# Decoder layer: quantised attention, long convolution filters and routed expert feed-forward

A Trainium2 kernel in raw Bass, and a series of changes to it. Each change is traced through the code, then its result is given.

The kernel runs one decoder layer over 8 batches of 256 tokens: attention with quantised weights and activations, 32 long convolution filters, and a feed-forward part with 8 routed experts and a shared one. Each engine has its own instruction stream, and every dependency between engines is a semaphore count, such as `x2Tb_copied` per tile or `sh_added` per shared result. Matmul results go through the eight banks of `ps`, which the phases reuse, and the scalar and vector engines evacuate them. The feed-forward part first handles tiles in four groups of `GT` = 4 (normalisation, routing, shared expert), then in eight rounds of two for the experts. The sync engine stores finished rows from the two slots of `orow`.

## The inputs

The reference program's inputs, by name, type and shape:

~~~text
x: float32 [8, 256, 512]
fside_S2_0: float32 [256]
ctx_2048: float32 [8, 256, 512]
L0_attn_w_qkv: float32 [1536, 512]
L0_attn_w_proj: float32 [512, 512]
L0_xattn_k: float32 [32, 512]
L0_ffn_gate: float32 [8, 512]
L0_ffn_expert_bias: float32 [8]
L0_ffn_w1: float32 [8, 256, 512]
L0_ffn_w2: float32 [8, 512, 256]
L0_ffn_w3: float32 [8, 256, 512]
L0_ffn_shared_w1: float32 [256, 512]
L0_ffn_shared_w2: float32 [512, 256]
L0_ffn_shared_w3: float32 [256, 512]
~~~

## The kernel

This version passes the check below. Parts that the changes do not touch are left out, as marked.

~~~python
from contextlib import ExitStack
import concourse.bass as bass
from concourse import mybir
from concourse.alu_op_type import AluOpType as ALU
F32 = mybir.dt.float32
BF16 = mybir.dt.bfloat16
U32 = mybir.dt.uint32
ACT = mybir.ActivationFunctionType
AX = mybir.AxisListType
P = 128
B, N, D = 8, 256, 512
HEADS, DH = 16, 32
SCALE = float(DH) ** -0.5
MASKED = -9.0e15 / SCALE
FH, FI = 32, 8
E_N, HID = 8, 256
TOK = B * N
TILES = TOK // P
TB = N // P
C = D // P
HG, G = 4, 4
MAGIC = 1.5 * 2.0 ** 23
LN_EPS = 1e-5
CLIP_EPS = 1e-5
CB = C * B
GT = 4
KB = 1024
def ds(i, n):
    return bass.ds(i, n)
class Steps:
    def __init__(self, engine, sem, per):
        self.engine, self.sem, self.per = engine, sem, per
    def begin(self, round_):
        self.base, self.k = round_ * self.per, 0
    def done(self, instruction):
        instruction.then_inc(self.sem, 1)
        self.k += 1
    def wait(self, apart=None):
        self.engine.wait_ge(self.sem, self.base + self.k)
        if apart is not None:
            self.engine.sem_inc(apart, 1)
    def end(self):
        assert self.k == self.per, (self.k, self.per)
def decoder_layer(nc, x, skip, ctx_t, wqkv_t, wproj_t, kpad, gate_t, ebias, w13_t, w2_t, sw13_t, sw2_t, out):
    stack = ExitStack()
    with stack:
        base = -(-nc.sbuf_base // 128) * 128
        def at(name, kb, shape, dt):
            return nc.alloc_sbuf_tensor_at(name, shape, dt, offset=base + int(kb * KB))
        def sem(name):
            return stack.enter_context(nc.semaphore(name))
# ... lines 52 to 81 left out
        def tiny(n):
            taken[0] += n
            assert taken[0] <= 192
            return small[:, taken[0] - n:taken[0]]
# ... lines 86 to 127 left out
        toep_dram = nc.dram_tensor("toep_dram", (FH, P, D), F32, kind="Internal").ap()
        ps = stack.enter_context(nc.psum_tensor("ps", [P, 8, 512], F32))
        def bank(i):
            return ps[:, i, :]
        def bank_bf(i):
            return ps[:, i, :].bitcast(BF16)
# ... lines 134 to 168 left out
        def filter_cols(buf, h):
            return buf[:, :, :].rearrange("p c (b t) -> p (c b) t", b=B)[:, :, ds(h * FI, FI)]
        def chunk_cols(buf, c, h):
            return buf[:, c, :].rearrange("p (b t) -> p b t", b=B)[:, :, ds(h * FI, FI)]
        def over_j(a):
            return a.unsqueeze(3).to_broadcast([P, a.shape[1], FI, FI])
        def over_i(a):
            return a.unsqueeze(2).to_broadcast([P, a.shape[1], FI, FI])
        block = stack.enter_context(nc.Block())
        @block.sync
        def _(sp):
            sp.dma_start(wstage[:, :, :], wqkv_t.rearrange("(c p) o -> p c o", p=P)).then_inc(w_in, 16)
            xv = x.rearrange("(t p) d -> p t d", p=P)
            sp.dma_start(x1[:, 0:TB, :], xv[:, 0:TB, :]).then_inc(x_first, 16)
            sp.dma_start(pstage[:, :, :], wproj_t.rearrange("(c p) o -> p c o", p=P)).then_inc(p_in, 16)
            sp.dma_start(x1[:, TB:TILES, :], xv[:, TB:TILES, :]).then_inc(x_rest, 16)
            sp.dma_start(ctxT[:, :, :], ctx_t.rearrange("(c p) t -> p c t", p=P)).then_inc(ctx_in, 16)
            sp.dma_start(skipb[:, :], bass.AP(skip.tensor, skip.offset, [[0, P], [1, FH * FI]])).then_inc(skip_in, 16)
            row = D + P - 1
            sp.dma_start(toep_dram, bass.AP(kpad.tensor, kpad.offset + P - 1,
                                            [[row, FH], [-1, P], [1, D]])).then_inc(toep_made, 16)
            sp.wait_ge(toep_made, 16)
            sp.wait_ge(pv_done, B * HEADS)
            for q in range(2):
                sp.dma_start(toep[:, q, :, :], toep_dram[4 * q:4 * q + 4].rearrange("h m f -> m h f")).then_inc(
                    toep_in[q], 16)
            with sp.Fori(1, FH // 8) as r:
                for q in range(2):
                    sp.wait_ge(filtered, r * 8 + 4 * q - 4)
                    sp.dma_start(toep[:, q, :, :], toep_dram[ds(r * 8 + 4 * q, 4)].rearrange(
                        "h m f -> m h f")).then_inc(toep_in[q], 16)
            sp.wait_ge(kv_dve, 2 * FH)
            sp.wait_ge(kv_pool, 2 * FH)
            sp.wait_ge(skprod_ready, FH)
            sp.dma_start(sw13[:, :, :], sw13_t.rearrange("(c p) o -> p c o", p=P)).then_inc(sw_in, 16)
            sp.dma_start(sw2[:, :, :], sw2_t.rearrange("(c p) o -> p c o", p=P)).then_inc(sw_in, 16)
            sp.dma_start(gate[:, :, :], gate_t.rearrange("(c p) e -> p c e", p=P)).then_inc(gate_in, 16)
            sp.dma_start(biasb[:, :], bass.AP(ebias.tensor, ebias.offset, [[0, P], [1, E_N]])).then_inc(gate_in, 16)
            ov = out.rearrange("(t p) d -> p t d", p=P)
            with sp.Fori(0, TILES // 2) as r:
                for s in range(2):
                    sp.wait_ge(out_ready, r * 2 + s + 1)
                    sp.dma_start(ov[:, ds(r * 2 + s, 1), :], orow[:, s:s + 1, :]).then_inc(stored, 16)
            sp.wait_ge(stored, 16 * TILES)
        @block.gpsimd
        def _(pool):
            nc.gpsimd.memset(ident[:, :], 0.0).then_inc(const_step, 1)
            nc.gpsimd.memset(mask[:, :], 0.0).then_inc(const_step, 1)
            nc.gpsimd.memset(ones[:, :], 1.0).then_inc(const_step, 1)
            nc.gpsimd.memset(half, -0.5).then_inc(const_step, 1)
            pool.wait_ge(const_step, 4)
            nc.gpsimd.affine_select(out=ident[:, :], in_=ident[:, :], compare_op=ALU.not_equal, fill=1.0,
                                    base=0, pattern=[[-1, P]], channel_multiplier=1).then_inc(const_step, 1)
            nc.gpsimd.affine_select(out=mask[:, :], in_=mask[:, :], compare_op=ALU.is_ge, fill=MASKED,
                                    base=0, pattern=[[-1, P]], channel_multiplier=1).then_inc(const_step, 1)
            pool.wait_ge(const_step, 6)
            nc.gpsimd.tensor_copy(identb[:, :], ident[:, :]).then_inc(consts_ready, 1)
            with pool.Fori(0, B) as b:
                pool.wait_ge(var_ready, b + 1)
                nc.gpsimd.tensor_tensor(rstd, vare, half.to_broadcast([P, TB]), ALU.pow).then_inc(rstd_ready, 1)
                pool.wait_ge(xn_ready, b + 1)
                nc.gpsimd.tensor_copy(x1[:, ds(b * TB, TB), :], xn[:, :, :]).then_inc(x1_stored, 1)
            pool.wait_ge(x1T_ready, B * TB)
            for e in range(E_N):
                pool.dma_start(w13[:, e, :, :], w13_t[e].rearrange("(c p) o -> p c o", p=P)).then_inc(w13_in, 16)
            pool.wait_ge(ctx_in, 16)
            pool.wait_ge(x1T_copied, B * TB)
            pool.wait_ge(skip_in, 16)
            def filter_step(h, s, reused):
                if reused:
                    pool.wait_ge(filtered, h - 1)
                    pool.sem_inc(pool_waited, 1)
                for mc in (2, 3):
                    nc.gpsimd.tensor_tensor(
                        kv[:, s, mc, :].rearrange("p (b i j) -> p b i j", b=B, i=FI),
                        over_j(chunk_cols(x1T, mc, h)), over_i(chunk_cols(ctxT, mc, h)),
                        ALU.mult).then_inc(kv_pool, 1)
                nc.gpsimd.tensor_tensor(t1[:, :, :], filter_cols(x1T, h), filter_cols(ctxT, h),
                                        ALU.mult).then_inc(skstep, 1)
                pool.wait_ge(skstep, h * 2 + 1)
                nc.gpsimd.tensor_tensor(t2[:, :, :], t1[:, :, :],
                                        skipb[:, ds(h * FI, FI)].unsqueeze(1).to_broadcast([P, CB, FI]),
                                        ALU.mult).then_inc(skprod_ready, 1)
                pool.wait_ge(wskip_ready, h + 1)
                pool.sem_inc(pool_waited, 1)
                nc.gpsimd.tensor_tensor(t3[:, :, :], filter_cols(ctxT, h),
                                        wskip[:, :].unsqueeze(2).to_broadcast([P, CB, FI]),
                                        ALU.mult).then_inc(skstep, 1)
                pool.wait_ge(skstep, h * 2 + 2)
                pool.wait_ge(red_ready, h + 1)
                pool.sem_inc(pool_waited, 1)
                nc.gpsimd.tensor_tensor(filter_cols(convT, h), red[:, s, :, :], t3[:, :, :],
                                        ALU.add).then_inc(conv_ready, 1)
            filter_step(0, 0, False)
            filter_step(1, 1, False)
            with pool.Fori(1, FH // 2) as r:
                for s in range(2):
                    filter_step(r * 2 + s, s, True)
            pool.wait_ge(filtered, FH)
            for e in range(E_N):
                pool.dma_start(w2[:, e, :, :], w2_t[e].rearrange("(c p) o -> p c o", p=P)).then_inc(w2_in, 16)
            nc.gpsimd.iota(iota8[:, :], pattern=[[1, E_N]], base=0, channel_multiplier=0,
                           allow_small_or_imprecise_dtypes=True).then_inc(iota_ready, 1)
            pool.wait_ge(conv_ready, FH)
            with pool.Fori(0, TILES // GT) as g:
                for i in range(GT):
                    nc.gpsimd.tensor_copy(stg[:, i, :, :], convT[:, :, ds(g * (GT * P) + i * P, P)]).then_inc(staged, 1)
                for i in range(GT):
                    pool.wait_ge(cvar_ready, g * GT + i + 1)
                    nc.gpsimd.tensor_tensor(crstd, cvare, half, ALU.pow).then_inc(crstd_ready, 1)
            with pool.Fori(0, TILES) as t:
                pool.wait_ge(yvar_ready, t + 1)
                nc.gpsimd.tensor_tensor(yrstd, yvare, half, ALU.pow).then_inc(yrstd_ready, 1)
        @block.scalar
        def _(act):
            act.wait_ge(w_in, 16)
            for c in range(C):
                if c > 0:
                    act.wait_ge(wabs_done, c)
                nc.scalar.activation(ps[:, 0:3, :], wstage[:, c, :].rearrange("p (s o) -> p s o", s=3), ACT.Abs,
                                     accum_out=wsum[:, c:c + 1]).then_inc(wabs_done, 1)
            act.wait_ge(p_in, 16)
            for c in range(C):
                if c > 0:
                    act.wait_ge(wabs_done, C + c)
                nc.scalar.activation(ps[:, 4, :], pstage[:, c, :], ACT.Abs,
                                     accum_out=wsum[:, C + c:C + c + 1]).then_inc(wabs_done, 1)
            act.wait_ge(wrounded, 1)
            nc.scalar.activation(wqkv[:, :, :], wstage[:, :, :], ACT.Copy, bias=-MAGIC).then_inc(wq_ready, 1)
            act.wait_ge(wrounded, 2)
            nc.scalar.activation(wproj[:, :, :], pstage[:, :, :], ACT.Copy, bias=-MAGIC).then_inc(wq_ready, 1)
            def front_copies(i, first):
                act.wait_ge(xqT_ready, i + 1)
                nc.scalar.activation(xqT[:, :, :], bank_bf(W0).rearrange("p (c n) -> p c n", c=C),
                                     ACT.Copy).then_inc(xqT_copied, 1)
                act.wait_ge(rs_ready, i + 1)
                if not first:
                    act.wait_ge(qk_scaled, i * HG)
                nc.scalar.activation(rowscale[:, :], bank(W1)[:, 0:N], ACT.Copy).then_inc(rs_copied, 1)
            def values(i):
                for t in range(TB):
                    act.wait_ge(v_ready, i * TB + t + 1)
                    nc.scalar.activation(vS[:, t, :], bank(W0 + t), ACT.Copy,
                                         scale=xinv[:, t:t + 1]).then_inc(v_scaled, 1)
            def exps(b, hg, first):
                for pair in range(2):
                    act.wait_ge(negmax_ready, b * 8 + hg * 2 + pair + 1)
                    if pair == 0 and (hg >= 2 or not first):
                        act.wait_ge(pT_ready, b * HEADS + hg * G - 4)
                    if hg == 0 and pair == 0 and not first:
                        act.wait_ge(rowsum_used, b)
                    for k in range(2):
                        g = pair * 2 + k
                        head = hg * G + g
                        for t in range(TB):
                            lo, hi = (0, P) if t == 0 else (P, 3 * P)
                            o = (hg % 2) * 8 + g * 2 + t
                            last = nc.scalar.activation(
                                probs[:, hg % 2, g, lo:hi], ps[:, g, lo:hi], ACT.Exp, scale=SCALE,
                                bias=negmax[:, o:o + 1],
                                accum_out=rowsum[:, t * HEADS + head:t * HEADS + head + 1])
                    last.then_inc(probs_ready, 1)
            def pT_copies(b, hg):
                for g in range(G - 1):
                    act.wait_ge(pT_ready, b * HEADS + hg * G + g + 1)
                    nc.scalar.activation(probsT[:, g, :], bank(W0 + g % 2)[:, 0:3 * P],
                                         ACT.Copy).then_inc(pT_copied_act, 1)
            def oqT_copies(j):
                for t in range(TB):
                    act.wait_ge(oqT_ready, j * TB + t + 1)
                    nc.scalar.activation(oqT[:, :, t * P:(t + 1) * P],
                                         bank_bf(W0 + t)[:, 0:D].rearrange("p (c n) -> p c n", c=C),
                                         ACT.Copy).then_inc(oqT_copied, 1)
            def x1T_copies(j):
                for t in range(TB):
                    act.wait_ge(x1T_ready, j * TB + t + 1)
                    nc.scalar.activation(x1T[:, :, ds(j * N + t * P, P)],
                                         bank(W0 + t).rearrange("p (c n) -> p c n", c=C),
                                         ACT.Copy).then_inc(x1T_copied, 1)
# ... lines 348 to 371 left out
            x1T_copies(B - 1)
            act.wait_ge(conv_ready, FH)
            with act.Fori(0, TILES // GT) as g:
                for i in range(GT):
                    act.wait_ge(x2T_ready, g * GT + i + 1)
                    src = bank(1).rearrange("p (c n) -> p c n", c=C)
                    nc.scalar.activation(x2T[:, :, i * P:(i + 1) * P], src, ACT.Copy).then_inc(x2T_copied, 1)
                    nc.scalar.activation(x2Tb[:, :, ds(g * (GT * P) + i * P, P)], src,
                                         ACT.Copy).then_inc(x2Tb_copied, 1)
                act.wait_ge(logits_ready, g + 1)
                nc.scalar.activation(scores, bank(2)[:, 0:GT * E_N], ACT.Sigmoid).then_inc(gates_ready, 1)
                act.wait_ge(sh_ready, g + 1)
                nc.scalar.activation(sig[:, :, :], ps[:, 3:5, :], ACT.Sigmoid).then_inc(sh_sig, 1)
            def silus(t, e):
                act.wait_ge(up_ready, t * E_N + e + 1)
                nc.scalar.activation(silu[:, e % 2, :], bank(e % 2)[:, 0:HID], ACT.Silu,
                                     scale=route[:, ds(t * E_N + e, 1)]).then_inc(silu_ready, 1)
            def hT_copy(t, e):
                act.wait_ge(hT_ready, t * E_N + e + 1)
                nc.scalar.activation(hT[:, e % 2, :, :], bank_bf(2 + e % 2)[:, 0:2 * P].rearrange(
                    "p (c n) -> p c n", c=2), ACT.Copy).then_inc(hT_copied, 1)
            act.wait_ge(route_ready, TILES // GT)
            with act.Fori(0, TILES // 2) as r:
                for s in range(2):
# ... lines 396 to 402 left out
        def _(dve):
            ws = Steps(dve, wstep, 7)
            ws.begin(0)
            dve.wait_ge(wabs_done, 2 * C)
            ws.done(nc.vector.reduce_sum(wtot, wsum.rearrange("p (w c) -> p w c", w=2), axis=AX.X))
            dve.wait_ge(wtot_ready, 1)
            ws.done(nc.vector.tensor_scalar(wmean[:, 0:1], bank(5)[:, 0:1], 1.0 / (3 * D * D), CLIP_EPS,
                                            ALU.mult, ALU.max))
            ws.done(nc.vector.tensor_scalar(wmean[:, 1:2], bank(5)[:, 1:2], 1.0 / (D * D), CLIP_EPS,
                                            ALU.mult, ALU.max))
            ws.wait()
            ws.done(nc.vector.reciprocal(wrecip, wmean))
            ws.done(nc.vector.tensor_scalar(wm127, wmean, 1.0 / 127.0, None, ALU.mult))
            ws.wait()
            for n, st in enumerate((wstage, pstage)):
                ws.done(nc.vector.tensor_scalar(st[:, :, :], st[:, :, :], wrecip[:, n:n + 1], MAGIC,
# ... lines 419 to 424 left out
            def quantise(src, amax, sc, inv, wcol, qf, q, st, ready):
                st.done(nc.vector.reduce_max(amax, src, axis=AX.X, apply_absolute_value=True))
                st.wait()
                st.done(nc.vector.tensor_scalar(amax, amax, CLIP_EPS, None, ALU.max))
                st.wait()
                st.done(nc.vector.reciprocal(sc, amax))
                st.done(nc.vector.tensor_scalar(inv, amax, wm127[:, wcol:wcol + 1], None, ALU.mult))
                st.wait()
                st.done(nc.vector.tensor_scalar(sc, sc, 127.0, None, ALU.mult))
                st.wait()
                for t in range(TB):
                    st.done(nc.vector.tensor_scalar(qf[:, t, :], src[:, t, :], sc[:, t:t + 1], MAGIC,
                                                    ALU.mult, ALU.add))
                st.wait()
                nc.vector.tensor_scalar(q[:, :, :], qf[:, :, :], MAGIC, 127.0, ALU.subtract,
                                        ALU.min).then_inc(ready, 1)
            fs = Steps(dve, fstep, 7)
            def front_quant(i, first):
                if first:
                    dve.wait_ge(x_first, 16)
                else:
                    dve.wait_ge(x_rest, 16)
                    dve.wait_ge(v_scaled, i * TB)
                fs.begin(i)
                quantise(x1[:, ds(i * TB, TB), :], xamax, xs, xinv, 0, xqf, xq, fs, xq_ready)
                fs.end()
            def front_diag(i):
                for t in range(TB):
                    last = nc.vector.tensor_scalar(diag[:, t, :], ident[:, :], xinv[:, t:t + 1], None, ALU.mult)
                last.then_inc(diag_ready, 1)
            def front_qk(i):
                dve.wait_ge(rs_copied, i + 1)
                for j in range(HG):
                    dve.wait_ge(qk_ready, i * HG + j + 1)
                    nc.vector.tensor_tensor(qkT[:, j, :, :], bank(W0 + j % 2).rearrange("p (s n) -> p s n", s=2),
                                            rowscale[:, :].unsqueeze(1).to_broadcast([P, 2, N]),
                                            ALU.mult).then_inc(qk_scaled, 1)
            ms = Steps(dve, mstep, 3)
            def maxima(b, hg):
                for pair in range(2):
                    u = b * 8 + hg * 2 + pair
                    heads = slice(pair * 2, pair * 2 + 2)
                    dve.wait_ge(scores_ready, u + 1)
                    ms.begin(u)
                    both = ps[:, heads, 0:4 * P].rearrange("p g (t n) -> p g t n", t=2)[:, :, :, 0:P]
                    ms.done(nc.vector.tensor_tensor(both, both, mask[:, :].unsqueeze(1).unsqueeze(1).to_broadcast(
                        [P, 2, TB, P]), ALU.add))
                    ms.wait()
                    for t in range(TB):
                        lo, hi = (0, P) if t == 0 else (P, 3 * P)
                        ms.done(nc.vector.reduce_max(maxneg.rearrange("p (g t) -> p g t", t=TB)[:, :, t],
                                                     ps[:, heads, lo:hi], axis=AX.X, negate=True))
                    ms.wait()
                    o = (hg % 2) * 8 + pair * 4
                    nc.vector.tensor_scalar(negmax[:, o:o + 4], maxneg, SCALE, None,
                                            ALU.mult).then_inc(negmax_ready, 1)
                    ms.end()
            def pT_copy(b, hg):
                g = G - 1
                dve.wait_ge(pT_ready, b * HEADS + hg * G + g + 1)
                nc.vector.tensor_copy(probsT[:, g, :], bank(W0 + g % 2)[:, 0:3 * P]).then_inc(pT_copied_dve, 1)
            os2 = Steps(dve, ostep, 8)
            def sums_recip(b):
                dve.wait_ge(probs_ready, b * 8 + 8)
                nc.vector.reciprocal(rrow, rowsum).then_inc(rowsum_used, 1)
            def attn_quant(b):
                dve.wait_ge(pv_done, b * HEADS + HEADS)
                dve.wait_ge(rowsum_used, b + 1)
                os2.begin(b)
                os2.done(nc.vector.tensor_tensor(
                    attn[:, :, :].rearrange("p t (h d) -> p (t h) d", h=HEADS),
                    ps[:, O0:O0 + TB, :].rearrange("p t (h d) -> p (t h) d", h=HEADS),
                    rrow.unsqueeze(2).to_broadcast([P, TB * HEADS, DH]), ALU.mult))
                os2.wait()
                quantise(attn[:, :, :], oamax, os_, oinv, 1, oqf, oq, os2, oq_ready)
                os2.end()
            ls = Steps(dve, lstep, 4)
            def normalise1(j):
                for t in range(TB):
                    dve.wait_ge(proj_ready, j * TB + t + 1)
                    nc.vector.scalar_tensor_tensor(resid[:, t, :], bank(O0 + t), oinv[:, t:t + 1],
                                                   x1[:, ds(j * TB + t, 1), :].squeeze(1), ALU.mult,
                                                   ALU.add).then_inc(resid_ready, 1)
                ls.begin(j)
                dve.wait_ge(resid_ready, j * TB + TB)
                for t in range(TB):
                    ls.done(nc.vector.bn_stats(stats[:, t * 6:t * 6 + 6], resid[:, t, :]))
                ls.wait(dve_waited)
                for t in range(TB):
                    ls.done(nc.vector.bn_aggr(mv[:, 2 * t:2 * t + 2], stats[:, t * 6:t * 6 + 6]))
                ls.wait()
                nc.vector.tensor_scalar(vare, mv.rearrange("p (t k) -> p t k", k=2)[:, :, 1], LN_EPS, None,
                                        ALU.add).then_inc(var_ready, 1)
                ls.end()
                dve.wait_ge(rstd_ready, j + 1)
                for t in range(TB):
                    last = nc.vector.tensor_scalar(xn[:, t, :], resid[:, t, :], mv[:, 2 * t:2 * t + 1],
                                                   rstd[:, t:t + 1], ALU.subtract, ALU.mult)
                last.then_inc(xn_ready, 1)
            def batch(b, first, final):
                maxima(b, 0)
                maxima(b, 1)
# ... lines 527 to 550 left out
            dve.wait_ge(x1T_copied, B * TB)
            dve.wait_ge(x1_stored, B)
            def build_kv(h, s, reused):
                if reused:
                    dve.wait_ge(filtered, h - 1)
                for mc in (0, 1):
                    nc.vector.tensor_tensor(
                        kv[:, s, mc, :].rearrange("p (b i j) -> p b i j", b=B, i=FI),
                        over_j(chunk_cols(x1T, mc, h)), over_i(chunk_cols(ctxT, mc, h)),
                        ALU.mult).then_inc(kv_dve, 1)
            def reduce_filter(h, s):
                dve.wait_ge(skprod_ready, h + 1)
                if not (isinstance(h, int) and h == 0):
                    dve.wait_ge(skstep, h * 2)
                nc.vector.reduce_sum(wskip[:, :], t2[:, :, :], axis=AX.X).then_inc(wskip_ready, 1)
                dve.wait_ge(filtered, h + 1)
                nc.vector.tensor_tensor(
# ... lines 568 to 573 left out
                nc.vector.reduce_sum(red[:, s, :, :], prod[:, :].rearrange("p (n i j) -> p n j i", n=CB, i=FI),
                                     axis=AX.X).then_inc(red_ready, 1)
            build_kv(0, 0, False)
            build_kv(1, 1, False)
# ... lines 578 to 592 left out
            with dve.Fori(0, TILES // GT) as g:
                for i in range(GT):
                    t = g * GT + i
                    dve.wait_ge(cT_ready, t + 1)
                    nc.vector.tensor_tensor(x2[:, i, :], bank(0), x1[:, ds(t, 1), :].squeeze(1),
                                            ALU.add).then_inc(cres_ready, 1)
                    dve.wait_ge(cres_ready, t + 1)
                    cs.begin(t)
                    cs.done(nc.vector.bn_stats(cstats, x2[:, i, :]))
                    cs.wait(dve_waited)
                    cs.done(nc.vector.bn_aggr(cmv, cstats))
                    cs.wait()
                    cs.end()
                    nc.vector.tensor_scalar(cvare, cmv[:, 1:2], LN_EPS, None, ALU.add).then_inc(cvar_ready, 1)
                    dve.wait_ge(crstd_ready, t + 1)
                    nc.vector.tensor_scalar(x2[:, i, :], x2[:, i, :], cmv[:, 0:1], crstd, ALU.subtract,
                                            ALU.mult).then_inc(x2_ready, 1)
                dve.wait_ge(gates_ready, g + 1)
                rs.begin(g)
                rs.done(nc.vector.tensor_tensor(
                    biased.rearrange("p (i e) -> p i e", i=GT), scores.rearrange("p (i e) -> p i e", i=GT),
                    biasb[:, :].unsqueeze(1).to_broadcast([P, GT, E_N]), ALU.add))
                rs.wait(dve_waited)
                for i in range(GT):
                    cols = slice(i * E_N, (i + 1) * E_N)
                    rs.done(nc.vector.max(top8, biased[:, cols]))
                    rs.wait(dve_waited)
                    rs.done(nc.vector.max_index(idx8[:, :], top8, biased[:, cols]))
                    rs.wait()
                    rs.done(nc.vector.tensor_copy(top2, idx8[:, 0:2]))
                    rs.wait()
                    rs.done(nc.vector.tensor_scalar(chosen[:, cols], iota8[:, :], top2[:, 0:1], None,
                                                    ALU.is_equal))
                    rs.wait()
                    last = nc.vector.scalar_tensor_tensor(chosen[:, cols], iota8[:, :], top2[:, 1:2],
                                                          chosen[:, cols], ALU.is_equal, ALU.add)
# ... lines 629 to 631 left out
                nc.vector.tensor_tensor(route[:, ds(g * (GT * E_N), GT * E_N)], chosen, scores,
                                        ALU.mult).then_inc(route_ready, 1)
                dve.wait_ge(sh_sig, g + 1)
                nc.vector.tensor_tensor(sig[:, :, :], sig[:, :, :], ps[:, 3:5, :], ALU.mult).then_inc(hstep, 1)
                dve.wait_ge(hstep, g * 2 + 1)
                nc.vector.tensor_tensor(hsT[:, :, :], sig[:, :, :], ps[:, 5:7, :], ALU.mult).then_inc(hstep, 1)
                for i in range(GT):
                    dve.wait_ge(sh_down, g * GT + i + 1)
                    nc.vector.tensor_tensor(x1[:, ds(g * GT + i, 1), :].squeeze(1), bank(7 if i % 2 == 0 else 0),
                                            x2[:, i, :], ALU.add).then_inc(sh_added, 1)
            ys = Steps(dve, ystep, 2)
            dve.wait_ge(sh_added, TILES)
            with dve.Fori(0, TILES // 2) as r:
                for s in range(2):
# ... lines 646 to 652 left out
                    nc.vector.tensor_tensor(y2[:, s, :], bank(4 + s), x1[:, ds(t, 1), :].squeeze(1),
                                            ALU.add).then_inc(y2_ready, 1)
                    dve.wait_ge(y2_ready, t + 1)
                    ys.begin(t)
                    ys.done(nc.vector.bn_stats(ystats, y2[:, s, :]))
                    ys.wait(dve_waited)
                    ys.done(nc.vector.bn_aggr(ymv, ystats))
                    ys.wait()
                    ys.end()
                    nc.vector.tensor_scalar(yvare, ymv[:, 1:2], LN_EPS, None, ALU.add).then_inc(yvar_ready, 1)
                    dve.wait_ge(yrstd_ready, t + 1)
                    if s == 1:
                        dve.wait_ge(stored, t * 16)
                    nc.vector.tensor_scalar(orow[:, s, :], y2[:, s, :], ymv[:, 0:1], yrstd, ALU.subtract,
                                            ALU.mult).then_inc(out_ready, 1)
        @block.tensor
        def _(pe):
            pe.wait_ge(consts_ready, 1)
            pe.wait_ge(wstep, 1)
            nc.tensor.matmul(bank(5)[:, 0:2], ones[:, :], wtot, start=True, stop=True).then_inc(wtot_ready, 1)
            def pT_evacuated(b, hg, g):
                if g == G - 1:
                    pe.wait_ge(pT_copied_dve, b * HG + hg + 1)
                else:
                    pe.wait_ge(pT_copied_act, b * 12 + hg * 3 + g + 1)
            def front_qk(i, prologue):
# ... lines 679 to 689 left out
                nc.tensor.matmul(bank(W1)[:, 0:N], ones[:, :], diag[:, :, :].rearrange("p t n -> p (t n)"),
                                 start=True, stop=True).then_inc(rs_ready, 1)
                pe.wait_ge(xqT_copied, i + 1)
                for j in range(HG):
# ... lines 694 to 703 left out
            def front_v(i, prologue):
                for t in range(TB):
                    if prologue:
                        pe.wait_ge(qk_scaled, i * HG + 3 + t)
                    else:
                        pT_evacuated(i - 1, 3, 2 + t)
                    for c in range(C):
                        last = nc.tensor.matmul(bank(W0 + t), xqT[:, c, t * P:(t + 1) * P], wqkv[:, c, 2 * D:3 * D],
                                                start=c == 0, stop=c == C - 1)
                    last.then_inc(v_ready, 1)
            def score(b, hg, first):
                pe.wait_ge(qk_scaled, b * HG + hg + 1)
                for pair in range(2):
                    if hg > 0 or not first:
                        pe.wait_ge(probs_ready, b * 8 + hg * 2 + pair - 1)
                    for g in (pair * 2, pair * 2 + 1):
                        rows = slice(g * DH, (g + 1) * DH)
                        for t in range(TB):
                            lo, hi = (0, P) if t == 0 else (P, 3 * P)
                            last = nc.tensor.matmul(ps[:, g, lo:hi], qkT[rows, hg, 0, t * P:(t + 1) * P],
                                                    qkT[rows, hg, 1, 0:(t + 1) * P], start=True, stop=True)
                    last.then_inc(scores_ready, 1)
            def weigh(b, hg, first, final):
                def pv(g):
                    pT_evacuated(b, hg, g)
                    h = hg * G + g
                    cols = slice(h * DH, (h + 1) * DH)
                    nc.tensor.matmul(bank(O0)[:, cols], probsT[:, g, 0:P], vS[:, 0, cols], start=True, stop=True)
                    nc.tensor.matmul(bank(O1)[:, cols], probsT[:, g, P:2 * P], vS[:, 0, cols],
                                     start=True, stop=False)
                    nc.tensor.matmul(bank(O1)[:, cols], probsT[:, g, 2 * P:3 * P], vS[:, 1, cols],
                                     start=False, stop=True).then_inc(pv_done, 1)
                pe.wait_ge(probs_ready, b * 8 + hg * 2 + 2)
                if hg == 0:
                    pe.wait_ge(v_scaled, b * TB + TB)
                for g in range(G):
                    if g >= 2:
                        pT_evacuated(b, hg, g - 2)
                    elif hg == 0:
                        if not first:
                            pe.wait_ge(x1T_copied, (b - 1) * TB + g + 1)
                    elif hg < 3:
                        pT_evacuated(b, hg - 1, g + 2)
                    elif final:
                        pT_evacuated(b, hg - 1, g + 2)
                    else:
                        pe.wait_ge(qk_scaled, (b + 1) * HG + 3 + g)
                    for k in range(3):
                        last = nc.tensor.transpose(bank(W0 + g % 2)[:, k * P:(k + 1) * P],
                                                   probs[:, hg % 2, g, k * P:(k + 1) * P], ident[:, :])
                    last.then_inc(pT_ready, 1)
                    if g >= 1:
                        if hg == 0 and g == 1 and not first:
                            pe.wait_ge(resid_ready, b * TB)
                        pv(g - 1)
                pv(G - 1)
# ... lines 760 to 776 left out
            def transpose_x1(j):
                pe.wait_ge(xn_ready, j + 1)
                for t in range(TB):
                    for c in range(C):
                        last = nc.tensor.transpose(bank(W0 + t)[:, c * P:(c + 1) * P],
                                                   xn[:, t, c * P:(c + 1) * P], ident[:, :])
                    last.then_inc(x1T_ready, 1)
# ... lines 784 to 823 left out
                                                    kv[:, s, mc, :], start=mc == 0, stop=mc == lc)
                    last.then_inc(filtered, 1)
            pe.wait_ge(prod_ready, FH)
            pe.wait_ge(gate_in, 32)
            pe.wait_ge(sw_in, 32)
            with pe.Fori(0, TILES // GT) as g:
                for i in range(GT):
                    t = g * GT + i
                    pe.wait_ge(staged, t + 1)
                    for c in range(C):
                        last = nc.tensor.transpose(bank(0)[:, c * P:(c + 1) * P], stg[:, i, c, :], ident[:, :])
                    last.then_inc(cT_ready, 1)
                    pe.wait_ge(x2_ready, t + 1)
                    if i >= 1:
                        pe.wait_ge(x2Tb_copied, t)
                    for c in range(C):
                        last = nc.tensor.transpose(bank(1)[:, c * P:(c + 1) * P], x2[:, i, c * P:(c + 1) * P],
                                                   ident[:, :])
                    last.then_inc(x2T_ready, 1)
                for i in range(GT):
                    pe.wait_ge(x2Tb_copied, g * GT + i + 1)
                    for c in range(C):
                        last = nc.tensor.matmul(bank(2)[:, i * E_N:(i + 1) * E_N], x2T[:, c, i * P:(i + 1) * P],
                                                gate[:, c, :], start=c == 0, stop=c == C - 1)
                last.then_inc(logits_ready, 1)
                for w in range(2):
                    for hc in range(2):
# ... lines 851 to 856 left out
                for i in range(GT):
                    if i >= 2:
                        pe.wait_ge(sh_added, g * GT + i - 1)
                    for hc in range(2):
                        last = nc.tensor.matmul(bank(7 if i % 2 == 0 else 0), hsT[:, hc, i * P:(i + 1) * P],
                                                sw2[:, hc, :], start=hc == 0, stop=hc == 1)
                    last.then_inc(sh_down, 1)
                pe.wait_ge(sh_added, g * GT + GT)
            def up(t, e):
                for c in range(C):
                    last = nc.tensor.matmul(bank(e % 2), x2Tb[:, c, ds(t * P, P)], w13[:, e, c, :],
                                            start=c == 0, stop=c == C - 1)
                last.then_inc(up_ready, 1)
            def transpose_h(t, e):
                pe.wait_ge(h_ready, t * E_N + e + 1)
                for c in range(2):
                    last = nc.tensor.transpose(bank_bf(2 + e % 2)[:, c * P:(c + 1) * P],
                                               hrow[:, e % 2, c * P:(c + 1) * P], identb[:, :])
                last.then_inc(hT_ready, 1)
            def down(t, s, e):
                pe.wait_ge(hT_copied, t * E_N + e + 1)
                for c in range(2):
                    last = nc.tensor.matmul(bank(4 + s), hT[:, e % 2, c, :], w2[:, e, c, :],
                                            start=e == 0 and c == 0, stop=e == E_N - 1 and c == 1)
                if e == E_N - 1:
                    last.then_inc(down_done, 1)
            pe.wait_ge(w13_in, 16 * E_N)
            pe.wait_ge(w2_in, 16 * E_N)
            pe.wait_ge(x2Tb_copied, TILES)
            pe.wait_ge(sh_added, TILES)
            with pe.Fori(0, TILES // 2) as r:
                for s in range(2):
                    t = r * 2 + s
                    up(t, 0)
                    for e in range(E_N):
                        if e + 1 < E_N:
                            up(t, e + 1)
                        transpose_h(t, e)
                        if e == 1 and s == 1:
                            pe.wait_ge(y2_ready, t)
                        if e >= 1:
                            down(t, s, e - 1)
                    down(t, s, E_N - 1)
def kernel(x, fside_S2_0, ctx_2048, L0_attn_w_qkv, L0_attn_w_proj, L0_xattn_k, L0_ffn_gate,
           L0_ffn_expert_bias, L0_ffn_w1, L0_ffn_w2, L0_ffn_w3, L0_ffn_shared_w1, L0_ffn_shared_w2,
           L0_ffn_shared_w3):
# ... lines 903 to 925 left out
    args = [nc.dram_tensor(n, v.shape, mybir.dt.from_np(v.dtype), kind="ExternalInput").ap()
            for n, v in arrays.items()]
    out = nc.dram_tensor("out", (TOK, D), F32, kind="ExternalOutput").ap()
# ... lines 929 to 932 left out
~~~

## The check

Each version is built for the chip and then run in the instruction-level simulator with its race detector on. The run must end, and the outputs must be finite and agree with the reference within bounds. A version can fail by a data race (a PSUM bank conflict among them), a semaphore race, a deadlock, NaN or inf, wrong values, a read of memory that it has not written, or a refusal by the build. The simulator fills memory that was never written with NaN and refuses most reads of bytes that still belong to an earlier tile.

## Change 1, to the kernel above

This one passes the check and is taken as given; some later changes start from it.

~~~diff
--- before.py
+++ after.py
@@ -379,6 +379,7 @@
                     nc.scalar.activation(x2Tb[:, :, ds(g * (GT * P) + i * P, P)], src,
                                          ACT.Copy).then_inc(x2Tb_copied, 1)
                 act.wait_ge(logits_ready, g + 1)
+                act.wait_ge(route_ready, g)
                 nc.scalar.activation(scores, bank(2)[:, 0:GT * E_N], ACT.Sigmoid).then_inc(gates_ready, 1)
                 act.wait_ge(sh_ready, g + 1)
                 nc.scalar.activation(sig[:, :, :], ps[:, 3:5, :], ACT.Sigmoid).then_inc(sh_sig, 1)
@@ -517,6 +518,8 @@
                                         ALU.add).then_inc(var_ready, 1)
                 ls.end()
                 dve.wait_ge(rstd_ready, j + 1)
+                dve.wait_ge(x1T_ready, j * TB)
+                dve.wait_ge(x1_stored, j)
                 for t in range(TB):
                     last = nc.vector.tensor_scalar(xn[:, t, :], resid[:, t, :], mv[:, 2 * t:2 * t + 1],
                                                    rstd[:, t:t + 1], ALU.subtract, ALU.mult)
@@ -827,6 +830,7 @@
             pe.wait_ge(gate_in, 32)
             pe.wait_ge(sw_in, 32)
             with pe.Fori(0, TILES // GT) as g:
+                pe.wait_ge(sh_added, g * GT)
                 for i in range(GT):
                     t = g * GT + i
                     pe.wait_ge(staged, t + 1)
@@ -834,14 +838,13 @@
                         last = nc.tensor.transpose(bank(0)[:, c * P:(c + 1) * P], stg[:, i, c, :], ident[:, :])
                     last.then_inc(cT_ready, 1)
                     pe.wait_ge(x2_ready, t + 1)
-                    if i >= 1:
-                        pe.wait_ge(x2Tb_copied, t)
+                    pe.wait_ge(x2Tb_copied, t)
                     for c in range(C):
                         last = nc.tensor.transpose(bank(1)[:, c * P:(c + 1) * P], x2[:, i, c * P:(c + 1) * P],
                                                    ident[:, :])
                     last.then_inc(x2T_ready, 1)
                 for i in range(GT):
-                    pe.wait_ge(x2Tb_copied, g * GT + i + 1)
+                    pe.wait_ge(x2T_copied, g * GT + i + 1)
                     for c in range(C):
                         last = nc.tensor.matmul(bank(2)[:, i * E_N:(i + 1) * E_N], x2T[:, c, i * P:(i + 1) * P],
                                                 gate[:, c, :], start=c == 0, stop=c == C - 1)
@@ -861,7 +864,6 @@
                         last = nc.tensor.matmul(bank(7 if i % 2 == 0 else 0), hsT[:, hc, i * P:(i + 1) * P],
                                                 sw2[:, hc, :], start=hc == 0, stop=hc == 1)
                     last.then_inc(sh_down, 1)
-                pe.wait_ge(sh_added, g * GT + GT)
             def up(t, e):
                 for c in range(C):
                     last = nc.tensor.matmul(bank(e % 2), x2Tb[:, c, ds(t * P, P)], w13[:, e, c, :],
@@ -885,6 +887,7 @@
             pe.wait_ge(x2Tb_copied, TILES)
             pe.wait_ge(sh_added, TILES)
             with pe.Fori(0, TILES // 2) as r:
+                pe.wait_ge(y2_ready, r * 2)
                 for s in range(2):
                     t = r * 2 + s
                     up(t, 0)
@@ -892,8 +895,6 @@
                         if e + 1 < E_N:
                             up(t, e + 1)
                         transpose_h(t, e)
-                        if e == 1 and s == 1:
-                            pe.wait_ge(y2_ready, t)
                         if e >= 1:
                             down(t, s, e - 1)
                     down(t, s, E_N - 1)
~~~

## Change 2, to the kernel above

~~~diff
--- before.py
+++ after.py
@@ -861,7 +861,6 @@
                         last = nc.tensor.matmul(bank(7 if i % 2 == 0 else 0), hsT[:, hc, i * P:(i + 1) * P],
                                                 sw2[:, hc, :], start=hc == 0, stop=hc == 1)
                     last.then_inc(sh_down, 1)
-                pe.wait_ge(sh_added, g * GT + GT)
             def up(t, e):
                 for c in range(C):
                     last = nc.tensor.matmul(bank(e % 2), x2Tb[:, c, ds(t * P, P)], w13[:, e, c, :],
~~~

The change removes the tensor engine's wait on `sh_added` at the end of each group round. Two things are to be checked: whether the next group's `stg` transposes write `bank(0)` only after the vector engine has read the last shared result there, and whether the next group's first shared matmul writes `bank(7)` only after the result held there has been added into `x1`.

In every group the results for i = 1 and i = 3 go to `bank(0)`. For i = 3 the vector engine waits for `sh_down` at 4g + 4, reads `bank(0)`, and only then increments `sh_added`. Inside the round the tensor engine's last wait on that count is `pe.wait_ge(sh_added, g * GT + i - 1)` at i = 3, which is 4g + 2 and covers i = 0 and i = 1. The next group's transposes into `bank(0)` wait for `staged` at 4g + 5. Pool makes that copy after `cvar_ready` 4g + 4, which the vector engine gives before it even waits for `gates_ready`. So once the i = 3 matmuls are issued the transposes may follow at once and write `bank(0)` during the read for i = 3.

`bank(7)` last holds i = 2. Its add precedes the next group's normalisation on the in-order vector queue, and the tensor engine waits for that group's `x2_ready` before its first shared matmul. That bank is safe, but `bank(0)` is accessed by two engines with nothing between them.

Verdict: it fails with a data race.

Result: the version failed with a data race.

~~~text
PsumBankConflict: PSUM bank conflict (core 0): DVE READ(ps) and the earlier PE WRITE(ps) both use PSUM bank 0, partitions 0-31, and nothing orders them: the earlier instruction is PE instruction #2005 and engine DVE is only synchronized with PE instructions through #2001. Two engines may not access one 2048-byte PSUM bank within the same 32-partition quadrant at the same time, reads included and whether or not their bytes overlap (here partitions 0-127 on PE and 0-127 on DVE): the bank is one single-ported RAM per partition and the hardware does not arbitrate. On trn2 the NEFF runs to completion and NRT reports TRAINIUM_NC_ERROR_TYPE_PSUM_COLLISION (NRT_EXEC_COMPLETED_WITH_ERR, code 1004), a colliding read can return corrupted data and a colliding Activation or DVE write is mostly dropped; measured for every pairing of a PE write, an Activation read or write and a DVE read or write in one block, clean across quadrants and across banks. Order the two with a semaphore wait, or put them on different banks. (neuron-cc's scheduler fences such pairs, in a pass concourse does not run; Tile serializes the accesses to each PSUM bank.)
[cut]
~~~

## Change 3, on top of change 1

~~~diff
--- before.py
+++ after.py
@@ -311,22 +311,19 @@
                     nc.scalar.activation(vS[:, t, :], bank(W0 + t), ACT.Copy,
                                          scale=xinv[:, t:t + 1]).then_inc(v_scaled, 1)
             def exps(b, hg, first):
-                for pair in range(2):
-                    act.wait_ge(negmax_ready, b * 8 + hg * 2 + pair + 1)
-                    if pair == 0 and (hg >= 2 or not first):
+                for t in range(TB):
+                    act.wait_ge(negmax_ready, b * 8 + hg * 2 + t + 1)
+                    if t == 0 and (hg >= 2 or not first):
                         act.wait_ge(pT_ready, b * HEADS + hg * G - 4)
-                    if hg == 0 and pair == 0 and not first:
+                    if hg == 0 and t == 0 and not first:
                         act.wait_ge(rowsum_used, b)
-                    for k in range(2):
-                        g = pair * 2 + k
+                    lo, hi = (0, P) if t == 0 else (P, 3 * P)
+                    for g in range(G):
                         head = hg * G + g
-                        for t in range(TB):
-                            lo, hi = (0, P) if t == 0 else (P, 3 * P)
-                            o = (hg % 2) * 8 + g * 2 + t
-                            last = nc.scalar.activation(
-                                probs[:, hg % 2, g, lo:hi], ps[:, g, lo:hi], ACT.Exp, scale=SCALE,
-                                bias=negmax[:, o:o + 1],
-                                accum_out=rowsum[:, t * HEADS + head:t * HEADS + head + 1])
+                        last = nc.scalar.activation(
+                            probs[:, hg % 2, g, lo:hi], ps[:, g, lo:hi], ACT.Exp, scale=SCALE,
+                            bias=negmax[:, (hg % 2) * 8 + t * 4 + g:(hg % 2) * 8 + t * 4 + g + 1],
+                            accum_out=rowsum[:, t * HEADS + head:t * HEADS + head + 1])
                     last.then_inc(probs_ready, 1)
             def pT_copies(b, hg):
                 for g in range(G - 1):
@@ -460,23 +457,19 @@
                     nc.vector.tensor_tensor(qkT[:, j, :, :], bank(W0 + j % 2).rearrange("p (s n) -> p s n", s=2),
                                             rowscale[:, :].unsqueeze(1).to_broadcast([P, 2, N]),
                                             ALU.mult).then_inc(qk_scaled, 1)
-            ms = Steps(dve, mstep, 3)
+            ms = Steps(dve, mstep, 2)
             def maxima(b, hg):
-                for pair in range(2):
-                    u = b * 8 + hg * 2 + pair
-                    heads = slice(pair * 2, pair * 2 + 2)
+                for t in range(TB):
+                    u = b * 8 + hg * 2 + t
+                    lo, hi = (0, P) if t == 0 else (P, 3 * P)
                     dve.wait_ge(scores_ready, u + 1)
                     ms.begin(u)
-                    both = ps[:, heads, 0:4 * P].rearrange("p g (t n) -> p g t n", t=2)[:, :, :, 0:P]
-                    ms.done(nc.vector.tensor_tensor(both, both, mask[:, :].unsqueeze(1).unsqueeze(1).to_broadcast(
-                        [P, 2, TB, P]), ALU.add))
+                    ms.done(nc.vector.tensor_tensor(ps[:, 0:G, hi - P:hi], ps[:, 0:G, hi - P:hi],
+                                                    mask[:, :].unsqueeze(1).to_broadcast([P, G, P]), ALU.add))
                     ms.wait()
-                    for t in range(TB):
-                        lo, hi = (0, P) if t == 0 else (P, 3 * P)
-                        ms.done(nc.vector.reduce_max(maxneg.rearrange("p (g t) -> p g t", t=TB)[:, :, t],
-                                                     ps[:, heads, lo:hi], axis=AX.X, negate=True))
+                    ms.done(nc.vector.reduce_max(maxneg, ps[:, 0:G, lo:hi], axis=AX.X, negate=True))
                     ms.wait()
-                    o = (hg % 2) * 8 + pair * 4
+                    o = (hg % 2) * 8 + t * 4
                     nc.vector.tensor_scalar(negmax[:, o:o + 4], maxneg, SCALE, None,
                                             ALU.mult).then_inc(negmax_ready, 1)
                     ms.end()
@@ -664,8 +657,7 @@
                     ys.end()
                     nc.vector.tensor_scalar(yvare, ymv[:, 1:2], LN_EPS, None, ALU.add).then_inc(yvar_ready, 1)
                     dve.wait_ge(yrstd_ready, t + 1)
-                    if s == 1:
-                        dve.wait_ge(stored, t * 16)
+                    dve.wait_ge(stored, r * 32)
                     nc.vector.tensor_scalar(orow[:, s, :], y2[:, s, :], ymv[:, 0:1], yrstd, ALU.subtract,
                                             ALU.mult).then_inc(out_ready, 1)
         @block.tensor
@@ -716,15 +708,14 @@
                     last.then_inc(v_ready, 1)
             def score(b, hg, first):
                 pe.wait_ge(qk_scaled, b * HG + hg + 1)
-                for pair in range(2):
+                for t in range(TB):
                     if hg > 0 or not first:
-                        pe.wait_ge(probs_ready, b * 8 + hg * 2 + pair - 1)
-                    for g in (pair * 2, pair * 2 + 1):
-                        rows = slice(g * DH, (g + 1) * DH)
-                        for t in range(TB):
-                            lo, hi = (0, P) if t == 0 else (P, 3 * P)
-                            last = nc.tensor.matmul(ps[:, g, lo:hi], qkT[rows, hg, 0, t * P:(t + 1) * P],
-                                                    qkT[rows, hg, 1, 0:(t + 1) * P], start=True, stop=True)
+                        pe.wait_ge(probs_ready, b * 8 + hg * 2 + t - 1)
+                    lo, hi = (0, P) if t == 0 else (P, 3 * P)
+                    for g in range(G):
+                        last = nc.tensor.matmul(ps[:, g, lo:hi], qkT[g * DH:(g + 1) * DH, hg, 0, t * P:(t + 1) * P],
+                                                qkT[g * DH:(g + 1) * DH, hg, 1, 0:(t + 1) * P],
+                                                start=True, stop=True)
                     last.then_inc(scores_ready, 1)
             def weigh(b, hg, first, final):
                 def pv(g):
~~~

The change splits the work of `score`, `maxima` and `exps` by query tile instead of by head pair, and waits for `stored` at `r * 32` before both `orow` slots. Two things are to be checked: whether no two engines access the same bank of `ps` at once across the two tiles, and whether the `negmax` columns `maxima` writes are those `exps` reads for each head and tile.

For t = 0 `score` writes `ps[:, g, 0:P]` for g = 0 to 3, which touches banks 0 to 3, and increments `scores_ready`. For t = 1 it writes columns 128 to 383 of the same four banks. In the first batch with hg = 0 the condition `if hg > 0 or not first` is false, so no wait separates the two. `maxima` meanwhile passes `scores_ready` 1 and adds the mask over `ps[:, 0:G, hi - P:hi]`, starting with bank 0, while the tensor engine may be writing bank 0 for t = 1. The columns are disjoint, but PSUM — Partial Sum Buffer in the Trainium skill says that a collision goes by bank and quadrant, not by address.

Later calls have the same hole: at t = 1 the count `b * 8 + hg * 2 + t - 1` names only units before this hg, and at t = 0 it omits the previous hg's t = 1. The first call meets it first.

The `negmax` columns agree: both sides use (hg % 2) * 8 + t * 4 + g. The bank sharing remains unordered.

Verdict: it fails with a data race.

Result: the version failed with a data race.

~~~text
PsumBankConflict: PSUM bank conflict (core 0): DVE READ(ps) and the earlier PE WRITE(ps) both use PSUM bank 0, partitions 0-31, and nothing orders them: the earlier instruction is PE instruction #55 and engine DVE is only synchronized with PE instructions through #54. Two engines may not access one 2048-byte PSUM bank within the same 32-partition quadrant at the same time, reads included and whether or not their bytes overlap (here partitions 0-127 on PE and 0-127 on DVE): the bank is one single-ported RAM per partition and the hardware does not arbitrate. On trn2 the NEFF runs to completion and NRT reports TRAINIUM_NC_ERROR_TYPE_PSUM_COLLISION (NRT_EXEC_COMPLETED_WITH_ERR, code 1004), a colliding read can return corrupted data and a colliding Activation or DVE write is mostly dropped; measured for every pairing of a PE write, an Activation read or write and a DVE read or write in one block, clean across quadrants and across banks. Order the two with a semaphore wait, or put them on different banks. (neuron-cc's scheduler fences such pairs, in a pass concourse does not run; Tile serializes the accesses to each PSUM bank.)
[cut]
~~~

## Change 4, on top of change 1

~~~diff
--- before.py
+++ after.py
@@ -602,7 +602,7 @@
                     dve.wait_ge(cres_ready, t + 1)
                     cs.begin(t)
                     cs.done(nc.vector.bn_stats(cstats, x2[:, i, :]))
-                    cs.wait(dve_waited)
+                    cs.wait(consts_ready)
                     cs.done(nc.vector.bn_aggr(cmv, cstats))
                     cs.wait()
                     cs.end()
@@ -615,7 +615,7 @@
                 rs.done(nc.vector.tensor_tensor(
                     biased.rearrange("p (i e) -> p i e", i=GT), scores.rearrange("p (i e) -> p i e", i=GT),
                     biasb[:, :].unsqueeze(1).to_broadcast([P, GT, E_N]), ALU.add))
-                rs.wait(dve_waited)
+                rs.wait(consts_ready)
                 for i in range(GT):
                     cols = slice(i * E_N, (i + 1) * E_N)
                     rs.done(nc.vector.max(top8, biased[:, cols]))
@@ -664,8 +664,7 @@
                     ys.end()
                     nc.vector.tensor_scalar(yvare, ymv[:, 1:2], LN_EPS, None, ALU.add).then_inc(yvar_ready, 1)
                     dve.wait_ge(yrstd_ready, t + 1)
-                    if s == 1:
-                        dve.wait_ge(stored, t * 16)
+                    dve.wait_ge(stored, r * 32)
                     nc.vector.tensor_scalar(orow[:, s, :], y2[:, s, :], ymv[:, 0:1], yrstd, ALU.subtract,
                                             ALU.mult).then_inc(out_ready, 1)
         @block.tensor
~~~

The change makes two vector-engine waits increment `consts_ready` instead of `dve_waited`, and waits for `stored` at `r * 32` before both `orow` slots. Two things are to be checked: whether every wait on `consts_ready` still implies that the constants are built now that two engines increment it, and whether each `orow` slot's previous store has completed before the slot is rewritten.

Pool adds 1 to `consts_ready` with its `identb` copy, behind `pool.wait_ge(const_step, 6)`: four memsets and two selects. The vector engine now adds 16 from `cs.wait`, one per tile, and 4 from `rs.wait`, one per group. All of these follow `dve.wait_ge(cT_ready, t + 1)`, whose increments come from tensor engine transposes, and that engine's stream opens with `pe.wait_ge(consts_ready, 1)`. No vector increment can therefore come before Pool's, and any value of at least 1 includes it. `Steps.wait` still performs its `wait_ge` on the step semaphore before the increment, so `bn_aggr` follows `bn_stats` and `max` follows the bias add.

A store of `orow` adds 16 and is issued only after its own `out_ready` count. At slot 0 of round r only the 2r stores of earlier rounds can exist, so `stored` at `r * 32` is reached when all of them have landed, the last users of both slots included. The slot 1 wait follows on the same queue, and a store of tile 2r then in flight cannot undo that. Both slots are free when written.

Verdict: it passes the check.

Result: the version passed the check.

## Change 5, to the kernel above

~~~diff
--- before.py
+++ after.py
@@ -283,8 +283,6 @@
         def _(act):
             act.wait_ge(w_in, 16)
             for c in range(C):
-                if c > 0:
-                    act.wait_ge(wabs_done, c)
                 nc.scalar.activation(ps[:, 0:3, :], wstage[:, c, :].rearrange("p (s o) -> p s o", s=3), ACT.Abs,
                                      accum_out=wsum[:, c:c + 1]).then_inc(wabs_done, 1)
             act.wait_ge(p_in, 16)
~~~

The change removes the scalar engine's wait on `wabs_done` between successive `Abs` activations over `wstage`, leaving the matching wait in the `pstage` loop. Two things are to be checked: whether the successive writes to `ps[:, 0:3, :]` are ordered with respect to one another, and whether every column of `wsum` is complete when the vector engine passes its `wabs_done` wait for `2 * C`.

The first loop issues C = 4 `Abs` activations, and each writes its full output to the same `ps[:, 0:3, :]`, banks 0 to 2, and its sum to one column of `wsum`. The first starts after `act.wait_ge(w_in, 16)`. With the `wabs_done` wait gone, the activation for c = 1 follows with no semaphore between them, and writes the 1536 columns that c = 0 wrote without waiting for that write to finish. The check requires such an order even within one engine, so the second write to `ps` is a race, already at c = 1.

The `wsum` columns are distinct: `wsum[:, c:c + 1]` for the first loop and columns 4 to 7 for the second. Each activation increments `wabs_done` on completion, so `dve.wait_ge(wabs_done, 2 * C)` needs all 8 and every column is complete there. The sums come from `accum_out`, not from the banks, and no two activations share a column. The unordered writes break the simulator's rule.

Verdict: it fails with a data race.

Result: the version failed with a data race.

~~~text
RaceCondition: Single-core race (core 0)
WRITE(ps) without proper synchronization with prior op WRITE(ps) which is Activation instruction #1, but this WRITE is only synchronized with Activation instructions through #0.
Prior Instruction I-440 : ACT Activation wait:S[w_in]>=16 out=[dt.float32@ps_set:[[4096, 128], [1, 1536]], dt.float32@small_77_set:[[192, 128], [1, 1]]] in=[dt.float32@wstage_53_set:[[6144, 128], [1, 1536]], 0, 1, 0] func=ActivationFunctionType.Abs  update:S[wabs_done]++1
Current Instruction I-441 : ACT Activation out=[dt.float32@ps_set:[[4096, 128], [1, 1536]], dt.float32@small_77_set+1:[[192, 128], [1, 1]]] in=[dt.float32@wstage_53_set+1536:[[6144, 128], [1, 1536]], 0, 1, 0] func=ActivationFunctionType.Abs  update:S[wabs_done]++1
~~~
